# A change to a kernel

A Trainium2 kernel in raw Bass for eight cores. Each change is traced through the code before it is run; then its result is given, and at the end why.

## The inputs

From the reference program:

~~~python
kernel_name = 'mk_seq_postln_d1_jaxref_1024_168f1f'
def setup_inputs(seed: int = 0):
    np.random.seed(seed)
    _w = jnp.asarray
    def _L0_attn_setup():
        import jax, jax.numpy as jnp
        import numpy as np
        EMBED_DIM = 1024
        NUM_HEADS = 16
        HEAD_DIM = EMBED_DIM // NUM_HEADS
        def _kernel_exp(x):
            return jnp.exp(x - jnp.max(x, axis=-1, keepdims=True))
        key = jax.random.key(seed)
        ks = jax.random.split(key, 9)
        s = 1.0 / np.sqrt(EMBED_DIM)
        inp = {'x': jax.random.normal(ks[0], (4, 8192, EMBED_DIM), dtype=jnp.float32)}
        for i, name in enumerate(['q', 'k', 'v', 'o']):
            inp[f'W{name}'] = jax.random.uniform(ks[1 + 2 * i], (EMBED_DIM, EMBED_DIM), jnp.float32, -s, s)
            inp[f'b{name}'] = jax.random.uniform(ks[2 + 2 * i], (EMBED_DIM,), jnp.float32, -s, s)
        return inp
    _L0_attn_in = _L0_attn_setup()
    def _L0_ffn_setup():
        import jax, jax.numpy as jnp
        import numpy as np
        EPS = 1e-05
        def _quantize(W):
            gamma = jnp.mean(jnp.abs(W))
            return jnp.clip(jnp.round(W / (gamma + EPS)), -1.0, 1.0)
        key = jax.random.key(seed)
        k_x, k_w1, k_b1, k_w2, k_b2 = jax.random.split(key, 5)
        n_embd = 1024
        d_ff = 4 * n_embd
        B, S = (4, 4096)
        bound1 = 1.0 / np.sqrt(n_embd)
        bound2 = 1.0 / np.sqrt(d_ff)
        x = jax.random.normal(k_x, (B, S, n_embd), dtype=jnp.float32)
        W1 = jax.random.uniform(k_w1, (d_ff, n_embd), jnp.float32, -bound1, bound1)
        b1 = jax.random.uniform(k_b1, (d_ff,), jnp.float32, -bound1, bound1)
        W2 = jax.random.uniform(k_w2, (n_embd, d_ff), jnp.float32, -bound2, bound2)
        b2 = jax.random.uniform(k_b2, (n_embd,), jnp.float32, -bound2, bound2)
        return {'x': x, 'W1': W1, 'b1': b1, 'W2': W2, 'b2': b2}
    _L0_ffn_in = _L0_ffn_setup()
    _d = {
        "L0_attn_x": _L0_attn_in["x"],
        "L0_attn_Wq": _L0_attn_in["Wq"],
        "L0_attn_bq": _L0_attn_in["bq"],
        "L0_attn_Wk": _L0_attn_in["Wk"],
        "L0_attn_bk": _L0_attn_in["bk"],
        "L0_attn_Wv": _L0_attn_in["Wv"],
        "L0_attn_bv": _L0_attn_in["bv"],
        "L0_attn_Wo": _L0_attn_in["Wo"],
        "L0_attn_bo": _L0_attn_in["bo"],
        "L0_ffn_W1": _L0_ffn_in["W1"],
        "L0_ffn_b1": _L0_ffn_in["b1"],
        "L0_ffn_W2": _L0_ffn_in["W2"],
        "L0_ffn_b2": _L0_ffn_in["b2"],
    }
    _x0 = _d["L0_attn_x"]
    _d["L0_attn_x"] = jax.random.normal(jax.random.fold_in(jax.random.key(seed), 1), (16, 2048, 1024), dtype=_x0.dtype)
    del _x0
    return _d
~~~

## The kernel

This version passes the check below. Parts that the changes do not touch are left out, as marked.

~~~python
import numpy as np
import concourse.bass as bass
import concourse.mybir as mybir
from concourse.bass_utils import run_bass_kernel_spmd
from concourse.alu_op_type import AluOpType
F32 = mybir.dt.float32
BF16 = mybir.dt.bfloat16
F16 = mybir.dt.float16
F8 = mybir.dt.float8e4
AF = mybir.ActivationFunctionType
AX = mybir.AxisListType
OP = AluOpType
NCORES = 8
NSEQ = 2
S = 2048
D = 1024
H = 16
HD = 64
NP = 8
F4 = 4096
F4C = 32
NT = 16
NTT = NSEQ * NT
NG = 8
NJ = 16
NPAIR = NG * NJ
NS = 8
NU = 16
# ... lines 29 to 39 left out
AT_W = 1376
# ... lines 41 to 44 left out
AT_B1 = 66976
# ... lines 46 to 49 left out
B1_BANK = (0, 1, 2, 3, 0, 1, 3)
W2_B11, W2_T2, W2_T3, W2_T1, W2_N4, W2_B21, W2_B22, W2_B12 = range(8)
H_A11, H_S2, H_S3, H_S1, H_A22, H_A12, H_S4 = range(7)
# ... lines 53 to 58 stand in the diff
def slab_uses():
    per = ([], [])
    for c in range(4):
# ... lines 62 to 114 left out
    for P in range(NPAIR):
# ... lines 116 to 123 left out
def build_program():
# ... lines 125 to 128 left out
    wkT = nc.dram_tensor("wkT", [NP, 128, D], F32, kind="ExternalInput").ap()
    wvT = nc.dram_tensor("wvT", [NP, 128, D], F32, kind="ExternalInput").ap()
# ... lines 131 to 135 left out
    bvd = nc.dram_tensor("bvd", [D], F32, kind="ExternalInput").ap()
    bod = nc.dram_tensor("bod", [D], F32, kind="ExternalInput").ap()
    b1d = nc.dram_tensor("b1d", [128, F4C], F32, kind="ExternalInput").ap()
    b2d = nc.dram_tensor("b2d", [D], F32, kind="ExternalInput").ap()
# ... lines 140 to 146 stand in the diff
    hd = nc.dram_tensor("hd", [NG, 4, 2, 128, NJ, 128], F32, kind="Internal").ap()
    ksum_hbm = nc.dram_tensor("ksum_hbm", [NSEQ, D], F32, kind="Internal").ap()
    gam_hbm = nc.dram_tensor("gam_hbm", [3, 1], F32, kind="Internal").ap()
    def stack(at, end, specs):
        got, open_ = {}, []
        if at:
            g = nc.sbuf_tensor(f"pad{at}_{specs[0][0]}", [128, at // 4], F32)
            g.__enter__()
            open_.append(g)
        size = at
        for name, shape, dt in specs:
            g = nc.sbuf_tensor(name, shape, dt)
            got[name] = g.__enter__()
            open_.append(g)
            size += -(-int(np.prod(shape[1:])) * {F32: 4, BF16: 2, F16: 2, F8: 1}[dt] // 32) * 32
        assert size <= end, (specs[0][0], size, end)
        for g in reversed(open_):
            g.__exit__(None, None, None)
        return got
    def two(m, name):
        return [m[name + "0"], m[name + "1"]]
# ... lines 168 to 170 left out
    ident, b1_c, db1, thr, gsum2, epsc, ksrow, bmx, hs = (
# ... lines 172 to 231 left out
    wo, qb, qs, mh, ml = two(m, "wo"), two(m, "qb"), two(m, "qs"), m["mh"], m["ml"]
# ... lines 233 to 239 left out
    qh, ql = two(m, "qh"), two(m, "ql")
# ... lines 241 to 243 left out
    def q_parts(n, r):
        return (qh[r], ql[r]) if n else (qh_first[r], ql_first[r])
    m = stack(AT_RA, SB_END, [("bq_r", [128, D], F32), ("ksrep", [128, D], F32),
                              ("u2q", [128, 512], F32), ("u3q", [128, 512], F32),
                              ("qTh0", [128, NP, 128], BF16), ("qTh1", [128, NP, 128], BF16),
# ... lines 249 to 260 stand in the diff
    m = stack(AT_KV, AT_RA, [("wok0", [128, 2, D], BF16), ("wok1", [128, 2, D], BF16)])
    wok = two(m, "wok")
    def wo_at(si, pr):
# ... lines 264 to 284 stand in the diff
    boph.append(m["boph1"])
    bopl.append(m["bopl1"])
    vsl, vout, vscr = two(m, "vsl"), two(m, "vout"), m["vscr"]
# ... lines 288 to 322 left out
    PB = [ps(f"p{i}") for i in range(8)]
    p0, p1, p2, p3, p4, p5, p6, p7 = PB
    mbank = (p4, p5, p6, p7)
    def mk(name):
        g = nc.semaphore(name)
        h = g.__enter__()
        held.append(g)
        return h
    def mks(name, n):
        return [mk(f"{name}{i}") for i in range(n)]
    d_bkvq, d_b1o2 = mk("d_bkvq"), mk("d_b1o2")
    d_xa, d_xb, d_wkq, d_wvq, d_wsl = mks("d_xa", 2), mks("d_xb", 2), mks("d_wkq", 8), mks("d_wvq", 4), mks("d_wsl", 2)
# ... lines 335 to 341 stand in the diff
    d_a22, d_ra, d_rb = mks("d_a22", 2), mks("d_ra", 2), mks("d_rb", 2)
    d_oa, d_ob = mks("d_oa", 2), mks("d_ob", 2)
# ... lines 344 to 354 stand in the diff
    v_xs, v_xl = mk("v_xs"), mk("v_xl")
    v_gfin, v_bmx, v_thr, v_qlt, v_qt = mk("v_gfin"), mk("v_bmx"), mk("v_thr"), mk("v_qlt"), mk("v_qt")
    v_ke, v_ve, v_qe = mk("v_ke"), mk("v_ve"), mk("v_qe")
    v_km, v_qm, v_kva, v_kvb, v_ksr = (mk(f"v_{n}") for n in ("km", "qm", "kva", "kvb", "ksr"))
    v_kvt, v_ml, v_qd, v_qn, v_ql = (mk(f"v_{n}") for n in ("kvt", "ml", "qd", "qn", "ql"))
    v_o, v_ln1, v_db1, v_xt, v_xo, v_v2 = mk("v_o"), mk("v_ln1"), mk("v_db1"), mk("v_xt"), mk("v_xo"), mk("v_v2")
    v_f = mk("v_f")
# ... lines 362 to 372 left out
    def slab_free(kind, k, b):
# ... lines 374 to 378 left out
        kind, k = uses[b][n - 1]
# ... lines 380 to 399 left out
    def x_block(w, a):
        t, c = (xa, xb)[int(a[0]) - 1][w % 2], 4 * (int(a[1]) - 1)
        lo = xk[:] if a == "21" else xlo[:, {"11": 0, "12": 4, "22": 5}[a], :, :]
        return cut(t, "p c (t two) -> p c t two")[:, c:c + 4, :, 1], lo
    def x_landed(w):
        n = 16 * (w // 2 + 1 + w % 2)
        return (d_xa[w % 2], n), (d_xb[w % 2], n)
# ... lines 407 to 412 stand in the diff
    def sync_program(e):
        def load_x(w):
            si, i = divmod(w % NM, NS)
# ... lines 416 to 420 left out
        def load_quarter(w, p, n, buf, sem):
            src = wkT if w == "k" else wvT
# ... lines 423 to 463 left out
        def load_xt(n, r):
            if n:
                e.wait_ge(v_o, 2 * (2 * (n - 1) + r) + 2)
            t = token_tile(n, r)
            e.dma_start(out=xt[r][:], in_=xtm[t // NT, t % NT, :, :]).then_inc(d_xt[r], 16)
        def turn_q(n, r):
            hi, lo = q_parts(n, r)
            if n:
                e.wait_ge(t_o, 2 * (n - 1) + r + 1)
            e.wait_ge(s_qh, 2 * n + r + 1)
            e.dma_start_transpose(out=qTh[r][:], in_=hi[:]).then_inc(d_qt[r], 16)
            e.wait_ge(v_ql, 2 * n + r + 1)
            e.dma_start_transpose(out=qTl[r][:], in_=lo[:]).then_inc(d_qt[r], 16)
        def load_ksrep(si):
            e.wait_ge(d_kso, 16 * (si + 1))
            if si:
                e.wait_ge(v_qd, 4 * NT)
            e.dma_start(out=ksrep[:], in_=ksum_hbm[si, :][None, :].broadcast_to([128, D])).then_inc(d_ksr, 16)
        def load_w1(j):
            e.dma_start(out=w1s[:, j, :, :, :].rearrange("p o c f -> p o (c f)"),
# ... lines 484 to 498 stand in the diff
            e.dma_start(out=vsl[r][:], in_=w2r[m + NJ * r, :, :]).then_inc(d_vsl[r], 16)
        def h_src(u, q):
# ... lines 501 to 503 left out
        def load_rest(u):
# ... lines 505 to 508 left out
            e.dma_start(out=rb[u % 2][:], in_=x1bd[tb, :, :]).then_inc(d_rb[u % 2], 16)
            e.dma_start(out=ra[u % 2][:], in_=x1bd[ta, :, :]).then_inc(d_ra[u % 2], 16)
# ... lines 511 to 575 left out
        for b in range(2):
            e.wait_ge(d_w1t[b], 16 * NJ // 2)
# ... lines 578 to 582 left out
        for n in range(NM):
# ... lines 584 to 591 left out
                turn_q(0, 1)
            if n:
# ... lines 594 to 610 stand in the diff
        for P in range(NPAIR):
            g, j = divmod(P, NJ)
            if j == 0 and g + 1 < NG:
                load_quarters(g + 1)
            if P == 0:
                for k in range(8, NJ):
# ... lines 617 to 623 stand in the diff
            for k in w2steps[P]:
# ... lines 625 to 631 stand in the diff
            e.wait_ge(d_vst[b], 16 * NJ // 2)
            e.wait_ge(d_h11[b], 32)
# ... lines 634 to 641 left out
        for i in range(2, 7):
            e.wait_ge(t_p, 7 * (NJ * (NG - 1) - (-(i - 1) * 8192 // 3584)))
            load_w2op(i)
        e.wait_ge(t_p, 7 * NPAIR)
# ... lines 646 to 669 left out
    def tensor_program(e):
        def blocks(w, wt, name, base, counter):
            for k, (a, n, bank) in enumerate(BLOCKS):
# ... lines 673 to 680 left out
                for c in range(4):
# ... lines 682 to 688 left out
                    last = e.matmul(out, lo[:, c, :], wt[:, s, 0, c, :], start=False, stop=(c == 3),
# ... lines 690 to 692 left out
        def product(w, i, wt, bank, adds, first=None):
            hi = x_hi(w, i)
            for c in range(4):
# ... lines 696 to 700 left out
                last = e.matmul(bank[:, :], xlo[:, i, c, :], wt[:, i, 0, c, :], start=False, stop=(c == 3),
# ... lines 702 to 758 left out
        def kv(m):
# ... lines 760 to 765 left out
            for r in range(2):
                for h in range(H):
                    pr, a = divmod(h, 2)
                    off = (pr % 4) * VW
                    last = e.matmul(PB[4 + pr // 4][64 * a:64 * a + 64, off:off + VW],
# ... lines 771 to 773 left out
        def k_sums(si):
            e.wait_ge(v_kva, 16 * (si + 1))
            e.wait_ge(v_ve, n_ve(NS * (si + 1) - 1, 5))
            if si == 0:
                e.wait_ge(v_gfin, 3)
                e.wait_ge(v_bmx, 2)
            e.transpose(p7[0:8, 0:128], kvacc[si][:].rearrange("p (a b) -> p a b", b=VW)[:, :, HD],
                        ident[:]).then_inc(t_kst, 1)
        def kv_transposed(si, banks):
# ... lines 783 to 786 left out
            else:
                e.wait_ge(v_qe, 30)
            for rr in range(2):
                for k in range(4):
                    pr = 4 * rr + k
                    last = e.transpose(banks[rr][:, k * 128:(k + 1) * 128],
                                       kvd[:, pr * 128:pr * 128 + 128], ident[:])
                last.then_inc(t_kvt, 1)
        def merged(si, ks):
            e.wait_ge(v_kvt, 2 * si + 2)
            for k in ks:
                pr, hf = divmod(k, 2)
# ... lines 799 to 806 stand in the diff
                    e.wait_ge(d_wo6, 16 * (10 if si else 6))
                if hf == 0 and si == 0 and pr >= 6:
# ... lines 809 to 811 left out
                bank = mbank[k % 4]
                cols = slice(hf * 512, hf * 512 + 512)
                e.matmul(bank[:, :], kvTh[:, pr, :], wo_at(si, pr)[:, 0, cols], start=True, stop=False)
                e.matmul(bank[:, :], kvTh[:, pr, :], wo_at(si, pr)[:, 1, cols], start=False, stop=False)
                e.matmul(bank[:, :], kvTl[:, pr, :], wo_at(si, pr)[:, 0, cols], start=False, stop=True).then_inc(t_m, 1)
# ... lines 817 to 825 stand in the diff
                if n % NS == 0 and c in (0, NP - 1):
                    e.wait_ge(v_ml, 16 * si + (14 if c == 0 and r == 0 else 16))
                sp = c == NP - 1
                e.matmul(pa[:, :], qh[:, c, :], mh[:, c, 0:512], start=(c == 0), stop=False)
                e.matmul(pb[:, :], qh[:, c, :], mh[:, c, 512:1024], start=(c == 0), stop=False)
                e.matmul(pa[:, :], qh[:, c, :], ml[:, c, 0:512], start=False, stop=False)
                e.matmul(pb[:, :], qh[:, c, :], ml[:, c, 512:1024], start=False, stop=False)
# ... lines 833 to 850 stand in the diff
            for i in range(7):
                bank = banks[B1_BANK[i]]
                if i == 0:
                    if g == 0 and j % 4 == 0:
# ... lines 855 to 879 stand in the diff
                    e.wait_ge(v_f, 5 * P + 1)
# ... lines 881 to 892 stand in the diff
            banks = PB[4 * (u % 2):4 * (u % 2) + 4]
            ops = ((fA11, lA11, 1), (fS2, lS2, 3), (fS3, lS3, 3), (fS1, lS1, 4),
                   (fA22[u % 2], lA22, 5), (fA12, lA12, 6), (fS4, lS4, 7))
            for i in range(7):
                bank = banks[B2_BANK[i]]
# ... lines 898 to 907 left out
                elif i == 1:
                    if u < 2:
                        e.wait_ge(v_f, 5 * (NPAIR - 2 + u) + 4)
# ... lines 911 to 929 left out
                for c in range(NJ):
                    e.matmul(bank[:, :], hi[:, c, :], w2op(i)[:, c, :], start=(not adds and c == 0), stop=False, skip_group_check=adds)
                    last = e.matmul(bank[:, :], lo[:, c, :], w2op(i)[:, c, :], start=False, stop=(c == NJ - 1), skip_group_check=adds)
# ... lines 933 to 935 left out
        for m in range(1, NM):
            for i in range(7):
# ... lines 938 to 940 left out
                if i == 3 and m == NS:
                    e.wait_ge(v_ve, n_ve(NS - 1, 5))
                    e.wait_ge(v_gfin, 2)
                    e.wait_ge(g_con, 5)
                    e.transpose(p7[0:2, 0:128], absps[:, 64:66], ident[:]).then_inc(t_gam, 1)
                    e.wait_ge(v_bmx, 1)
                    e.transpose(p7[0:1, 128:256], absps[:, 72:73], ident[:]).then_inc(t_gam, 1)
# ... lines 948 to 954 left out
        for n in range(NM):
            for i in range(7):
                q_product(n, i)
                if i == 2:
                    if n == 0:
                        kv(NM - 1)
# ... lines 961 to 974 stand in the diff
                merged(1, range(8, 16))
            if n:
                o_proj(n - 1, 0)
                if n == 4:
                    kv_transposed(1, (p2, p3))
                o_proj(n - 1, 1)
# ... lines 981 to 993 stand in the diff
    def scalar_program(e):
        def w_hi(w, p, n):
# ... lines 996 to 1002 left out
            e.activation(dst[:, W_SLOT[n], 0, 2 * p:2 * p + 2, :], wbuf[w, p, n][:], AF.Identity).then_inc(s_wh, 1)
        def wq_hi(c, i):
# ... lines 1005 to 1015 left out
            src = (wsl[0][:, 0:512], wt2[:], wsl[0][:, 512:1024], wt1[:], wsl[1][:, 0:512], wt2[:],
# ... lines 1017 to 1040 left out
        def kv_hi(si):
# ... lines 1042 to 1046 left out
            banks = (p2, p3) if si else (p6, p7)
# ... lines 1048 to 1075 left out
        def v_c11(m):
            e.wait_ge(t_x, 7 * m + 5)
            e.wait_ge(t_kv, m)
            e.activation(v_heads(1, 0), p4[:, :].rearrange("p (a b) -> p a b", b=HD), AF.Identity).then_inc(s_v11, 1)
        def v_block(m, k):
# ... lines 1081 to 1083 left out
            e.activation(v_heads(1 - k % 2, k // 2), PB[4 + k][:, :].rearrange("p (a b) -> p a b", b=HD),
                         AF.Identity).then_inc(s_v11, 1)
        def q_start(n):
            e.wait_ge(t_x, 7 * (NM + n) + 1)
            if n:
                e.wait_ge(v_qe, 6 * n)
            else:
                e.wait_ge(t_kv, NM)
            e.activation(u2q[:], p0[:, :], AF.Identity).then_inc(s_qs1, 1)
        def q_exp(n, r):
            e.wait_ge(v_qm, 3 * (2 * n + r) + 3)
            e.activation(qs[r][:], qs[r][:], AF.Exp).then_inc(s_qexp, 1)
# ... lines 1096 to 1114 stand in the diff
            e.activation(junk[:], x1[b][:], AF.Identity, accum_out=lnt[:, b:b + 1]).then_inc(s_ln1, 1)
        def ln1_rest(n, b):
            k = 2 * n + b
            e.wait_ge(v_ln1, 2 * k + 2)
            e.activation(junk[:], x1[b][:], AF.Square, scale=D ** -0.5, bias=lnt[:, 4 + b:5 + b],
                         accum_out=lnt[:, 6 + b:7 + b]).then_inc(s_ln1, 1)
            e.wait_ge(s_ln1, 6 * k + 2)
            e.activation(lnt[:, 8 + b:9 + b], lnt[:, 6 + b:7 + b], AF.Ln, bias=epsc[:, 0:1]).then_inc(s_ln1, 1)
            e.wait_ge(s_ln1, 6 * k + 3)
            e.activation(lnt[:, 10 + b:11 + b], lnt[:, 8 + b:9 + b], AF.Exp, scale=-0.5).then_inc(s_ln1, 1)
            e.wait_ge(s_ln1, 6 * k + 4)
            e.activation(lnt[:, 12 + b:13 + b], lnt[:, 2 + b:3 + b], AF.Identity,
                         scale=lnt[:, 10 + b:11 + b]).then_inc(s_ln1, 1)
            e.wait_ge(s_ln1, 6 * k + 5)
# ... lines 1129 to 1146 stand in the diff
            if P >= 2:
                e.wait_ge(v_f, 5 * (P - 2) + 1)
            if P == 0:
# ... lines 1150 to 1152 left out
        def f1_rest(P):
            b, j = P % 2, P % NJ
            bt, jj = divmod(P, 4)
            e.wait_ge(t_p, 7 * P + 5)
# ... lines 1157 to 1160 left out
            e.wait_ge(v_f, 5 * P + 3)
            e.activation(st22[bt % 2][:, :, jj, :], st22[bt % 2][:, :, jj, :], AF.Relu,
                         bias=db1[:, j:j + 1]).then_inc(s_h22, 1)
            e.wait_ge(v_f, 5 * P + 4)
# ... lines 1165 to 1239 left out
        for n in range(NM):
# ... lines 1241 to 1248 left out
            if n >= 2:
                ln1_rest(n - 2, 1)
            if n == 1:
# ... lines 1252 to 1260 stand in the diff
            if n == 0:
                q_start(1)
                kv_hi(0)
# ... lines 1264 to 1278 left out
        x_operand_hi(0, 1)
        ln1_sum(NM - 2, 1)
# ... lines 1281 to 1302 stand in the diff
            if u:
                ln2_sums(u - 1)
# ... lines 1305 to 1307 left out
            e.activation(s1u[b][:], PB[4 * b][:, :], AF.Identity).then_inc(s_us1, 1)
# ... lines 1309 to 1312 left out
        e.activation(junk2[:], rb[1][:], AF.Identity, accum_out=lnt2[:, 1:2]).then_inc(s_ln2, 1)
# ... lines 1314 to 1321 left out
        e.activation(rb[1][:], rb[1][:], AF.Identity, bias=lnt2[:, 13:14], scale=lnt2[:, 11:12]).then_inc(s_ln2, 1)
# ... lines 1323 to 1341 left out
    def vector_program(e):
# ... lines 1343 to 1367 left out
        def x_lo(w, i):
# ... lines 1369 to 1374 left out
            if i in (0, 4, 5):
                x_ready(w)
                src = xb[w % 2][:, 4:8, :] if i == 5 else xa[w % 2][:, i:i + 4, :]
            else:
                e.wait_ge(v_xs, 4 * (w - 1) + {2: 1, 3: 2, 1: 3, 6: 4}[i])
                src = {2: xS3, 3: xS1, 1: xS2, 6: xS4}[i][:]
# ... lines 1381 to 1441 left out
        def wq_lo(c, i):
            n = 7 * c + i
            src = (wsl[0][:, 0:512], wt2[:], wsl[0][:, 512:1024], wt1[:], wsl[1][:, 0:512], wt2[:],
# ... lines 1445 to 1651 left out
        def kv_lo(si):
            banks = (p2, p3) if si else (p6, p7)
# ... lines 1654 to 1708 left out
        def q_norm(n, r):
            k = 2 * n + r
            e.wait_ge(s_qexp, k + 1)
            if n % NS == 0:
                e.wait_ge(d_ksr, 16 * (n // NS + 1))
# ... lines 1714 to 1716 left out
            e.tensor_reduce(one(den[r]), heads(prod), axis=AX.X, op=OP.add).then_inc(v_qd, 1)
            e.wait_ge(v_qd, 4 * k + 2)
            e.tensor_scalar(den[r][:], den[r][:], EPS_DEN, None, op0=OP.add).then_inc(v_qd, 1)
            e.wait_ge(v_qd, 4 * k + 3)
            e.reciprocal(den[r][:], den[r][:]).then_inc(v_qd, 1)
# ... lines 1722 to 1724 left out
        def q_lo(n, r):
            hi, lo = q_parts(n, r)
            e.wait_ge(s_qh, 2 * n + r + 1)
            e.tensor_tensor(lo[:], qs[r][:], hi[:], op=OP.subtract).then_inc(v_ql, 1)
        def o_out(n, r):
# ... lines 1730 to 1736 stand in the diff
                add(x1[r][:, cols], PB[4 + 2 * r + hf][:, :], xt[r][:, cols]).then_inc(v_o, 1)
        def ln1_mean(n, r):
            k = 2 * n + r
            e.wait_ge(s_ln1, 6 * k + 1)
            e.tensor_scalar(lnt[:, 2 + r:3 + r], lnt[:, r:r + 1], -1.0 / D, None, op0=OP.mult).then_inc(v_ln1, 1)
            e.tensor_scalar(lnt[:, 4 + r:5 + r], lnt[:, r:r + 1], -(D ** -1.5), None, op0=OP.mult).then_inc(v_ln1, 1)
        def x_operand(g, k):
            if k in (0, 1, 3, 6):
                if k == 0:
                    e.wait_ge(d_xq[0], 16 * (g + 1))
                    e.wait_ge(d_xq[1], 16 * (g + 1))
                    e.tensor_tensor(tT1[:], xq[1][:], xq[0][:], op=OP.subtract).then_inc(v_xt, 1)
                elif k == 1:
                    e.wait_ge(d_xq[3], 16 * (g + 1))
# ... lines 1751 to 1770 stand in the diff
            bt, jj = divmod(P, 4)
            k1, k64, k7, k5 = PB[4 * b:4 * b + 4]
# ... lines 1773 to 1776 left out
            e.wait_ge(t_p, 7 * P + 2)
            e.wait_ge(s_s1, P + 1)
            e.scalar_tensor_tensor(u2p[b][:], k64[:, 0:256], hs[:, 1:2], s1p[b][:], op0=OP.mult, op1=OP.add).then_inc(v_f, 1)
            e.wait_ge(t_p, 7 * P + 3)
            e.wait_ge(v_f, 5 * P + 1)
            e.scalar_tensor_tensor(u3p[b][:], k7[:, 0:256], hs[:, 1:2], u2p[b][:], op0=OP.mult, op1=OP.add).then_inc(v_f, 1)
            e.wait_ge(t_p, 7 * P + 4)
            e.wait_ge(v_f, 5 * P + 2)
# ... lines 1785 to 1788 left out
            e.scalar_tensor_tensor(st(st22), sq(k5), hs[:, 1:2], sq(u3p[b]), op0=OP.mult, op1=OP.add).then_inc(v_f, 1)
# ... lines 1790 to 2182 left out
        o_out(NM - 1, 1)
        for P in range(NPAIR):
            g, j = divmod(P, NJ)
# ... lines 2186 to 2194 stand in the diff
                if j == 4:
                    h_a11(0)
                elif j == 5:
# ... lines 2198 to 2242 left out
    def gpsimd_program(e):
# ... lines 2244 to 2246 left out
        def w1_sums(j):
# ... lines 2248 to 2250 left out
            e.tensor_tensor(qo[:, W1_S3, :], qo[:, W1_A11, :], qo[:, W1_A21, :], op=OP.subtract, saturate=False).then_inc(g_qc, 1)
            e.wait_ge(g_qc, 4 * j + 1)
            e.tensor_tensor(qo[:, W1_S2, :], qo[:, W1_S1, :], qo[:, W1_A11, :], op=OP.subtract, saturate=False).then_inc(g_qc, 1)
            e.wait_ge(g_qc, 4 * j + 3)
            e.tensor_tensor(qo[:, W1_S4, :], qo[:, W1_A12, :], qo[:, W1_S2, :], op=OP.subtract, saturate=False).then_inc(g_qc, 1)
            e.wait_ge(g_qc, 4 * j + 4)
            e.dma_start(out=w1t[j, :, :, :], in_=qo[:, 1:8, :]).then_inc(d_w1t[j % 2], 16)
        def xt_bias(n, r):
            e.wait_ge(d_xt[r], 16 * (n + 1))
            if n == 0:
                e.wait_ge(d_b1o2, 32)
                e.wait_ge(t_m, 1)
            e.tensor_tensor(xt[r][:], xt[r][:], bo_r[:], op=OP.add).then_inc(g_xt, 1)
# ... lines 2264 to 2273 stand in the diff
                e.wait_ge(d_b1o2, 48)
            e.wait_ge(d_rb[b], 16 * (u // 2 + 1))
            e.tensor_tensor(rb[b][:], rb[b][:], b2_r[:], op=OP.add).then_inc(g_res, 1)
# ... lines 2277 to 2285 left out
        e.memset(ident[:], 0.0).then_inc(g_con, 1)
# ... lines 2287 to 2319 left out
        for n in range(NM):
            more = n + 1 < NM
            if more:
                xt_bias(n + 1, 0)
            store_x1(n, 0)
# ... lines 2325 to 2332 stand in the diff
                    m = k // 8
                    e.wait_ge(v_v2, k + 1)
# ... lines 2335 to 2340 left out
        for u in range(NU):
            ta, tb = tiles(u)
            b = u % 2
            last = u == NU - 1
            e.wait_ge(s_ln2, 8 * u + (5 if last else 7))
            e.dma_start(out=out[tb // NT, tb % NT, :, :], in_=rb[b][:]).then_inc(d_ob[b], 16)
            e.wait_ge(s_ln2, 8 * u + (12 if last else 8))
            cols = slice(0, 512 if last else D)
            e.dma_start(out=out[ta // NT, ta % NT, :, cols], in_=ra[b][:, cols]).then_inc(d_oa[b], 16)
            if u + 2 < NU:
                add_b2(u + 2)
        for b in range(2):
# ... lines 2353 to 2359 stand in the diff
            e.wait_ge(d_h22[b], 16 * NPAIR // 8)
            e.wait_ge(d_vst[b], 16 * NJ // 2)
            e.wait_ge(d_w1t[b], 16 * NJ // 2)
            e.wait_ge(d_wos[b], 16 * NP // 2)
# ... lines 2364 to 2367 left out
    with nc.Block() as block:
        @block.sync
        def _(e):
            sync_program(e)
        @block.tensor
        def _(e):
            tensor_program(e)
        @block.vector
        def _(e):
            vector_program(e)
        @block.scalar
        def _(e):
            scalar_program(e)
        @block.gpsimd
        def _(e):
# ... lines 2383 to 2422 left out
~~~

## The check

Each version is built for the chip and then run in the instruction-level simulator with its race detector on. The run must end, and the outputs must be finite and agree with the reference within bounds. A version can fail by a data race, a semaphore race, a deadlock, NaN or inf, wrong values, a read of memory that it has not written, or a refusal by the build. The simulator fills memory that was never written with NaN and refuses most reads of bytes that still belong to an earlier tile.

## Change 1, to the kernel above

~~~diff
--- before.py
+++ after.py
@@ -53,6 +53,7 @@
 B2_BANK = (0, 1, 2, 3, 1, 0, 3)
 NQOP = 8 * NJ
 NM = 16
+NPROD = 7
 VW = HD + 1
 VPB = -(-H * VW * 4 // 32) * 32
 GAM_NEAR = 14
@@ -140,7 +141,6 @@
     out = nc.dram_tensor("out", [NSEQ, NT, 128, D], F32, kind="ExternalOutput").ap()
     w1t = nc.dram_tensor("w1t", [NJ, 128, 7, 512], F8, kind="Internal").ap()
     w2t = nc.dram_tensor("w2t", [7, 128, NJ, 512], F8, kind="Internal").ap()
-    x1td = nc.dram_tensor("x1td", [NG, 128, NP, 512], F32, kind="Internal").ap()
     wqd = nc.dram_tensor("wqd", [7, 128, 2, 4, 512], BF16, kind="Internal").ap()
     wod = nc.dram_tensor("wod", [NP, 128, 2, D], BF16, kind="Internal").ap()
     x1bd = nc.dram_tensor("x1bd", [NTT, 128, D], F32, kind="Internal").ap()
@@ -249,12 +249,12 @@
                               ("qTl0", [128, NP, 128], BF16), ("qTl1", [128, NP, 128], BF16),
                               ("bo_r", [128, D], F32), ("xt0", [128, D], F32), ("xt1", [128, D], F32),
                               ("x10", [128, D], F32), ("x11", [128, D], F32),
-                              ("x1T0", [128, NP, 128], F32), ("x1T1", [128, NP, 128], F32),
+                              ("spare0", [128, D], F32), ("spare1", [128, D], F32),
                               ("kvTh", [128, NP, 128], BF16), ("kvTl", [128, NP, 128], BF16),
                               ("junk", [128, D], BF16), ("nma0", [128, H], F32), ("nma1", [128, H], F32),
                               ("den0", [128, H], F32), ("den1", [128, H], F32), ("lnt", [128, 16], F32)])
     bq_r, ksrep, bo_r, u2q, u3q = (m[n] for n in ("bq_r", "ksrep", "bo_r", "u2q", "u3q"))
-    qTh, qTl, xt, x1, x1T, nm, den = (two(m, n) for n in ("qTh", "qTl", "xt", "x1", "x1T", "nma", "den"))
+    qTh, qTl, xt, x1, nm, den = (two(m, n) for n in ("qTh", "qTl", "xt", "x1", "nma", "den"))
     kvTh, kvTl, junk, lnt = (m[n] for n in ("kvTh", "kvTl", "junk", "lnt"))
     m = stack(AT_RA + 32768, SB_END, [(f"wox{i}", [128, 2, D], BF16) for i in range(4)])
     wox = [m[f"wox{i}"] for i in range(4)]
@@ -264,21 +264,23 @@
         if si == 0:
             return wox[pr - 2] if 2 <= pr < 6 else wo[pr % 2]
         return (wo[0], wo[1], wok[0], wok[1])[pr % 4]
-    m = stack(AT_W, AT_B1, [("xq0", [128, 4, 256], F32), ("xq1", [128, 4, 256], F32),
-                             ("xq2", [128, 4, 256], F32), ("xq3", [128, 4, 256], F32),
-                             ("tT1", [128, 4, 256], F32), ("tT2", [128, 4, 256], F32),
-                             ("tT3", [128, 4, 256], F32), ("tN4", [128, 4, 256], F32),
-                             ("boph0", [128, 7, 4, 256], BF16), ("bopl0", [128, 7, 4, 256], F16),
+    m = stack(AT_W, AT_B1, [("xq0", [128, 2, 512], F32), ("xq1", [128, 2, 512], F32),
+                             ("xq2", [128, 2, 512], F32), ("xq3", [128, 2, 512], F32),
+                             ("tT1", [128, 2, 512], F32), ("tT2", [128, 2, 512], F32),
+                             ("tN4", [128, 2, 512], F32),
+                             ("xth0", [128, 1024], BF16), ("xth1", [128, 1024], BF16),
+                             ("boph0", [128, 7, 8, 128], BF16), ("bopl0", [128, 7, 8, 128], F16),
                              ("s1p0", [128, 256], F32), ("s1p1", [128, 256], F32),
                              ("u2p0", [128, 256], F32), ("u2p1", [128, 256], F32)])
     xq = [m[f"xq{i}"] for i in range(4)]
-    tT1, tT2, tT3, tN4 = m["tT1"], m["tT2"], m["tT3"], m["tN4"]
+    tT1, tT2, tN4, xth = m["tT1"], m["tT2"], m["tN4"], two(m, "xth")
     boph, bopl, s1p, u2p = [m["boph0"]], [m["bopl0"]], two(m, "s1p"), two(m, "u2p")
     m = stack(AT_B1, AT_RB, [("w1s", [128, NJ, 7, 4, 128], F8),
-                               ("u3p0", [128, 256], F32), ("u3p1", [128, 256], F32)])
-    w1s, u3p = m["w1s"], two(m, "u3p")
+                               ("u3p0", [128, 256], F32), ("u3p1", [128, 256], F32),
+                               ("xtl0", [128, 1024], F16), ("xtl1", [128, 1024], F16)])
+    w1s, u3p, xtl = m["w1s"], two(m, "u3p"), two(m, "xtl")
     m = stack(AT_RB, SB_END, [(f"st{q}{b}", [128, 2, 4, 128], F32) for q in (11, 12, 21, 22) for b in (0, 1)] +
-              [("boph1", [128, 7, 4, 256], BF16), ("bopl1", [128, 7, 4, 256], F16),
+              [("boph1", [128, 7, 8, 128], BF16), ("bopl1", [128, 7, 8, 128], F16),
                ("vsl0", [128, D], F32), ("vsl1", [128, D], F32),
                ("vout0", [128, 8, 512], F8), ("vout1", [128, 8, 512], F8), ("vscr", [128, D], F8)])
     st11, st12, st21, st22 = (two(m, f"st{q}") for q in (11, 12, 21, 22))
@@ -335,7 +337,7 @@
     d_wqs, d_wos, d_wo = mks("d_wqs", 4), mks("d_wos", 2), mks("d_wo", 2)
     d_wo6, d_gsl, d_wop = mk("d_wo6"), mks("d_gsl", 2), mks("d_wop", 2)
     d_xt, d_gam, d_gamb, d_kso, d_ksr = mks("d_xt", 2), mk("d_gam"), mk("d_gamb"), mk("d_kso"), mk("d_ksr")
-    d_w1t, d_x1t, d_x1b = mks("d_w1t", 2), mks("d_x1t", 2), mks("d_x1b", 2)
+    d_w1t, d_x1b = mks("d_w1t", 2), mks("d_x1b", 2)
     d_w1, d_xq, d_vsl, d_vst = mks("d_w1", 4), mks("d_xq", 4), mks("d_vsl", 2), mks("d_vst", 2)
     d_h11, d_h12, d_h21, d_h22 = mks("d_h11", 2), mks("d_h12", 2), mks("d_h21", 2), mks("d_h22", 2)
     d_w2, d_a11, d_a21, d_a12 = mks("d_w2", 4), mk("d_a11"), mk("d_a21"), mk("d_a12")
@@ -344,11 +346,11 @@
     d_qt = d_gsl
     g_con, g_qc, g_xt, g_res = mk("g_con"), mk("g_qc"), mk("g_xt"), mk("g_res")
     t_k, t_x, t_kv, t_gam, t_kst = mk("t_k"), mk("t_x"), mk("t_kv"), mk("t_gam"), mk("t_kst")
-    t_kvt, t_m, t_o, t_x1 = mk("t_kvt"), mk("t_m"), mk("t_o"), mk("t_x1")
+    t_kvt, t_m, t_o, d_xh, d_xl = mk("t_kvt"), mk("t_m"), mk("t_o"), mks("d_xh", 2), mks("d_xl", 2)
     t_p, t_u = mk("t_p"), mk("t_u")
     s_wh, s_qwh, s_woh, s_gam, s_kexp = mk("s_wh"), mk("s_qwh"), mk("s_woh"), mk("s_gam"), mk("s_kexp")
     s_ks1, s_vs1, s_v11, s_qs1 = mk("s_ks1"), mk("s_vs1"), mk("s_v11"), mk("s_qs1")
-    s_kvt, s_mh, s_qexp, s_qh, s_x1T, s_ln1 = (mk(f"s_{n}") for n in ("kvt", "mh", "qexp", "qh", "x1T", "ln1"))
+    s_kvt, s_mh, s_qexp, s_qh, s_ln1 = (mk(f"s_{n}") for n in ("kvt", "mh", "qexp", "qh", "ln1"))
     s_s1, s_h11, s_h21, s_h22, s_xo = mk("s_s1"), mk("s_h11"), mk("s_h21"), mk("s_h22"), mk("s_xo")
     s_us1, s_ln2 = mk("s_us1"), mk("s_ln2")
     v_wt, v_wlo, v_qwt, v_qwl, v_wol = mk("v_wt"), mk("v_wlo"), mk("v_qwt"), mk("v_qwl"), mk("v_wol")
@@ -407,6 +409,15 @@
     X_NEED = (1, 3, 3, 4, 5, 6, 7)
     def token_tile(n, r):
         return 2 * n + 1 - r
+    def operand(g, i):
+        k = NPROD * g + i
+        return k, k % 2, 16 * (k // 2 + 1)
+    X_LO = (2, 4, 5, 7, 8, 9, 10)
+    def hi_slots(g):
+        return (2, 4, 6, 8, 10, 12, 13) if g == 0 else (1, 3, 5, 7, 9, 11, 13)
+    def lo_slots(g):
+        return (3, 5, 7, 9, 11, 13, 14) if g == 0 else (2, 4, 6, 8, 10, 12, 14)
+    SUM_SLOTS = (1, 2, 4, 8)
     def tiles(u):
         g, s = divmod(u, 2)
         return 4 * g + s, 4 * g + 2 + s
@@ -484,15 +495,24 @@
                         in_=w1t[j, :, :, :]).then_inc(d_w1[j // 4], 16)
         def load_quarters(g):
             for b in range(2):
-                e.wait_ge(d_x1t[b], 16 * (2 * g + 2))
+                e.wait_ge(d_x1b[b], 16 * (2 * g + 2))
             if g:
                 e.wait_ge(v_xo, 7 * g)
             else:
                 e.wait_ge(t_x, 7 * 2 * NM)
             for i in range(4):
                 dh, th = divmod(i, 2)
-                e.dma_start(out=xq[i][:], in_=x1td[g, :, 4 * dh:4 * dh + 4, 256 * th:256 * th + 256]
+                t = 4 * g + 2 * th
+                e.dma_start(out=xq[i][:], in_=x1bd[t:t + 2, :, 512 * dh:512 * dh + 512].rearrange("s p d -> p s d")
                             ).then_inc(d_xq[i], 16)
+        def turn_x(g, i):
+            k, b, _ = operand(g, i)
+            if g >= 2:
+                e.wait_ge(t_p, 7 * NJ * (g - 1))
+            e.wait_ge(s_xo, k + 1)
+            e.dma_start_transpose(out=boph[g % 2][:, i, :, :], in_=xth[b][:]).then_inc(d_xh[b], 16)
+            e.wait_ge(v_xo, k + 1)
+            e.dma_start_transpose(out=bopl[g % 2][:, i, :, :], in_=xtl[b][:]).then_inc(d_xl[b], 16)
         def load_w2_slab(m, r):
             if m:
                 e.wait_ge(v_v2, 8 * (m - 1) + 2 + 2 * r)
@@ -594,17 +614,23 @@
                 turn_q(n, 0)
                 load_xt(n, 0)
                 turn_q(n, 1)
-                load_xt(n, 1)
+                if n < NM - 1:
+                    load_xt(n, 1)
             if n == NS:
                 load_wo(1, range(4, NP))
             if n == NS - 1:
                 load_ksrep(1)
             if n == 6:
                 load_wo(1, range(4))
+        turn_x(0, 0)
         for r in range(2):
             e.wait_ge(d_qt[r], QT0 + 32 * NM)
         for j in range(4):
             load_w1(j)
+        turn_x(0, 1)
+        load_xt(NM - 1, 1)
+        for i in range(2, 7):
+            turn_x(0, i)
         e.wait_ge(t_o, 2 * NM)
         for j in range(4, 8):
             load_w1(j)
@@ -617,7 +643,6 @@
                     load_w1(k)
             if P == 3:
                 for b in range(2):
-                    e.wait_ge(d_x1t[b], 16 * NT)
                     e.wait_ge(d_x1b[b], 16 * NT)
                 load_w2_slab(0, 0)
                 load_w2_slab(0, 1)
@@ -625,7 +650,11 @@
                 mm, step = divmod(k, 8)
                 if mm + 1 < NJ and step in (2, 4):
                     load_w2_slab(mm + 1, step // 2 - 1)
-        e.wait_ge(v_xo, 7 * NG)
+            if g + 1 < NG and j in lo_slots(g):
+                turn_x(g + 1, lo_slots(g).index(j))
+        for b in range(2):
+            e.wait_ge(d_xh[b], 8 * NPROD * NG)
+            e.wait_ge(d_xl[b], 8 * NPROD * NG)
         e.wait_ge(t_p, 7 * NJ * (NG - 1))
         e.wait_ge(v_v2, NQOP)
         for b in range(2):
@@ -799,8 +828,6 @@
                 n = 16 * si + k
                 if si and k in (0, 2):
                     e.wait_ge(v_o, 4 * (NS - 1) + k + 2)
-                elif si and k == 8:
-                    e.wait_ge(s_x1T, 4 * NS)
                 if k >= 4:
                     e.wait_ge(v_ml, n - 3)
                 if k == 0:
@@ -817,9 +844,7 @@
         def o_proj(n, r):
             si = n // NS
             e.wait_ge(d_qt[r], QT0 + 32 * (n + 1))
-            if 1 <= n <= NM - 2:
-                e.wait_ge(s_x1T, 4 * (n - 1) + 2 * r + 2)
-            elif n == NM - 1:
+            if n:
                 e.wait_ge(v_o, 4 * (n - 1) + 2 * r + 2)
             pa, pb, qh, ql = PB[4 + 2 * r], PB[5 + 2 * r], qTh[r], qTl[r]
             for c in range(NP):
@@ -833,18 +858,6 @@
                 e.matmul(pa[:, :], ql[:, c, :], mh[:, c, 0:512], start=False, stop=sp)
                 last = e.matmul(pb[:, :], ql[:, c, :], mh[:, c, 512:1024], start=False, stop=sp)
             last.then_inc(t_o, 1)
-        def x1_transposed(n, r, banks):
-            e.wait_ge(s_ln1, 6 * (2 * n + r + 1))
-            if n == NS - 1:
-                e.wait_ge(v_ml, 24)
-            elif n == NM - 2:
-                e.wait_ge(v_qe, 6 * NM)
-            for rr in range(2):
-                for k in range(4):
-                    c = 4 * rr + k
-                    last = e.transpose(banks[rr][:, k * 128:(k + 1) * 128],
-                                       x1[r][:, c * 128:(c + 1) * 128], ident[:])
-                last.then_inc(t_x1, 1)
         def ffn1(P):
             g, j = divmod(P, NJ)
             banks = PB[4 * (P % 2):4 * (P % 2) + 4]
@@ -855,25 +868,16 @@
                         e.wait_ge(d_w1[j // 4], 64)
                     if P == 0:
                         e.wait_ge(v_qe, 6 * NM)
-                        e.wait_ge(s_x1T, 4 * (NM - 2) + 2)
                     elif P == 1:
                         e.wait_ge(v_o, 4 * NM)
                     else:
                         e.wait_ge(s_h11, P - 1)
                 elif i == 1 and P >= 2:
                     e.wait_ge(v_f, 5 * (P - 2) + 4)
-                elif i == 2:
-                    if P == 0:
-                        e.wait_ge(s_x1T, 4 * (NM - 1))
-                    elif P in (2, 4):
-                        e.wait_ge(s_x1T, 4 * (NM - 1) + P - 1)
-                    elif P >= 3:
-                        e.wait_ge(v_f, 5 * (P - 2) + 2)
-                elif i == 3:
-                    if P in (2, 4):
-                        e.wait_ge(s_x1T, 4 * (NM - 1) + P)
-                    elif P >= 3:
-                        e.wait_ge(v_f, 5 * (P - 2) + 5)
+                elif i == 2 and P >= 2:
+                    e.wait_ge(v_f, 5 * (P - 2) + 2)
+                elif i == 3 and P >= 2:
+                    e.wait_ge(v_f, 5 * (P - 2) + 5)
                 elif i == 4:
                     e.wait_ge(s_s1, P + 1)
                 elif i == 5:
@@ -881,12 +885,14 @@
                 elif i == 6:
                     e.wait_ge(v_f, 5 * P + 3)
                 if j == 0:
-                    e.wait_ge(v_xo, 7 * g + i + 1)
+                    _, b, n = operand(g, i)
+                    e.wait_ge(d_xh[b], n)
+                    e.wait_ge(d_xl[b], n)
                 adds = i in (4, 6)
                 for c in range(4):
-                    e.matmul(bank[:, 0:256], w1s[:, j, i, c, :], boph[g % 2][:, i, c, :],
+                    e.matmul(bank[:, 0:256], w1s[:, j, i, c, :], boph[g % 2][:, i, c::4, :],
                              start=(not adds and c == 0), stop=False, skip_group_check=adds)
-                    last = e.matmul(bank[:, 0:256], w1s[:, j, i, c, :], bopl[g % 2][:, i, c, :],
+                    last = e.matmul(bank[:, 0:256], w1s[:, j, i, c, :], bopl[g % 2][:, i, c::4, :],
                                     start=False, stop=(c == 3), skip_group_check=adds)
                 last.then_inc(t_p, 1)
         def ffn2(u):
@@ -961,14 +967,8 @@
                 elif i == 3:
                     if n == 1:
                         kv_transposed(0, (p6, p7))
-                elif i == 4:
-                    if n == 0:
-                        k_sums(1)
-                    elif n >= 2:
-                        x1_transposed(n - 2, 0, (p4, p5))
-                elif i == 5:
-                    if n >= 2:
-                        x1_transposed(n - 2, 1, (p6, p7))
+                elif i == 4 and n == 0:
+                    k_sums(1)
             if n == 1:
                 merged(0, range(16))
             if n == NS + 1:
@@ -981,13 +981,8 @@
             if n == NS:
                 merged(1, range(8))
         o_proj(NM - 1, 0)
-        x1_transposed(NM - 2, 0, (p0, p1))
-        x1_transposed(NM - 2, 1, (p2, p3))
         o_proj(NM - 1, 1)
         for P in range(NPAIR):
-            if P in (2, 4):
-                e.wait_ge(v_f, 5 * (P - 2) + 5)
-                x1_transposed(NM - 1, P // 2 - 1, (p2, p3))
             ffn1(P)
         for u in range(NU):
             ffn2(u)
@@ -1096,19 +1091,6 @@
         def q_hi(n, r):
             e.wait_ge(v_qn, 2 * n + r + 1)
             e.activation(q_parts(n, r)[0][:], qs[r][:], AF.Identity).then_inc(s_qh, 1)
-        def x1_turned(n, r):
-            if n < NM - 2:
-                banks = PB[4 + 2 * r:6 + 2 * r]
-            elif n == NM - 2:
-                banks = PB[2 * r:2 * r + 2]
-            else:
-                banks = (p2, p3)
-            for rr in range(2):
-                e.wait_ge(t_x1, 4 * n + 2 * r + rr + 1)
-                if n:
-                    e.wait_ge(d_x1t[r], 16 * n)
-                e.activation(x1T[r][:, 4 * rr:4 * rr + 4, :].rearrange("p a b -> p (a b)"), banks[rr][:, :],
-                             AF.Identity).then_inc(s_x1T, 1)
         def ln1_sum(n, b):
             k = 2 * n + b
             e.wait_ge(v_o, 2 * k + 2)
@@ -1129,18 +1111,16 @@
             e.activation(x1[b][:], x1[b][:], AF.Identity, bias=lnt[:, 12 + b:13 + b],
                          scale=lnt[:, 10 + b:11 + b]).then_inc(s_ln1, 1)
         def x_operand_hi(g, i):
-            src = (xq[0], tT2, tT3, tT1, xq[2], tN4, xq[3])[i]
-            if i == 0:
-                e.wait_ge(d_xq[0], 16 * (g + 1))
-                if g >= 2:
-                    e.wait_ge(t_p, 7 * NJ * (g - 1))
-            elif i == 4:
-                e.wait_ge(d_xq[2], 16 * (g + 1))
-            elif i == 6:
-                e.wait_ge(d_xq[3], 16 * (g + 1))
+            src = (xq[0], tT2, xq[1], tT1, xq[2], tN4, xq[3])[i]
+            k = NPROD * g + i
+            if i in (0, 4, 6):
+                e.wait_ge(d_xq[(0, 0, 0, 0, 2, 0, 3)[i]], 16 * (g + 1))
             else:
                 e.wait_ge(v_xt, 4 * g + (0, 2, 3, 1, 0, 4, 0)[i])
-            e.activation(boph[g % 2][:, i, :, :], src[:], AF.Identity).then_inc(s_xo, 1)
+            if k >= 2:
+                _, b, n = operand(*divmod(k - 2, NPROD))
+                e.wait_ge(d_xh[b], n)
+            e.activation(xth[k % 2][:], src[:].rearrange("p s d -> p (s d)"), AF.Identity).then_inc(s_xo, 1)
         def f1_start(P):
             b = P % 2
             e.wait_ge(t_p, 7 * P + 1)
@@ -1252,9 +1232,6 @@
                 q_hi(0, 0)
                 m_hi(0, range(16))
                 q_hi(0, 1)
-            if n >= 2:
-                x1_turned(n - 2, 0)
-                x1_turned(n - 2, 1)
             if n == NS + 1:
                 m_hi(1, range(8, 16))
             q_exp(n, 0)
@@ -1281,22 +1258,17 @@
         ln1_rest(NM - 2, 1)
         for i in range(2, 7):
             x_operand_hi(0, i)
-        x1_turned(NM - 2, 0)
         ln1_sum(NM - 1, 0)
         ln1_rest(NM - 1, 0)
-        x1_turned(NM - 2, 1)
         for P in range(NPAIR):
             g, j = divmod(P, NJ)
-            if P in (2, 4):
-                x1_turned(NM - 1, P // 2 - 1)
             f1_start(P)
             if P == 0:
                 ln1_sum(NM - 1, 1)
             elif P == 1:
                 ln1_rest(NM - 1, 1)
-            late = 3 if g == 0 else 0
-            if g + 1 < NG and j - late in (2, 4, 6, 7, 8, 9, 10):
-                x_operand_hi(g + 1, (2, 4, 6, 7, 8, 9, 10).index(j - late))
+            if g + 1 < NG and j in hi_slots(g):
+                x_operand_hi(g + 1, hi_slots(g).index(j))
             f1_rest(P)
         for u in range(NU):
             b = u % 2
@@ -1730,7 +1702,6 @@
             e.wait_ge(t_o, 2 * n + r + 1)
             e.wait_ge(g_xt, 2 * n + r + 1)
             if n:
-                e.wait_ge(t_x1, 4 * (n - 1) + 2 * r + 2)
                 e.wait_ge(d_x1b[r], 16 * n)
             for hf in range(2):
                 cols = slice(512 * hf, 512 * hf + 512)
@@ -1751,20 +1722,20 @@
                     e.wait_ge(v_xt, 4 * g + 1)
                     e.tensor_tensor(tT2[:], xq[3][:], tT1[:], op=OP.subtract).then_inc(v_xt, 1)
                 elif k == 3:
-                    e.tensor_tensor(tT3[:], xq[3][:], xq[1][:], op=OP.subtract).then_inc(v_xt, 1)
+                    e.tensor_tensor(xq[1][:], xq[3][:], xq[1][:], op=OP.subtract).then_inc(v_xt, 1)
                 else:
                     e.wait_ge(d_xq[2], 16 * (g + 1))
                     e.wait_ge(v_xt, 4 * g + 2)
                     e.tensor_tensor(tN4[:], xq[2][:], tT2[:], op=OP.subtract).then_inc(v_xt, 1)
             else:
-                i = (2, 4, 5, 7, 8, 9, 10).index(k)
-                src = (xq[0], tT2, tT3, tT1, xq[2], tN4, xq[3])[i]
-                e.wait_ge(s_xo, 7 * g + i + 1)
-                if g == 1 and i == 4:
-                    for b in range(2):
-                        e.wait_ge(d_x1b[b], 16 * NT)
-                        e.wait_ge(d_x1t[b], 16 * NT)
-                e.tensor_tensor(bopl[g % 2][:, i, :, :], src[:], boph[g % 2][:, i, :, :],
+                i = X_LO.index(k)
+                src = (xq[0], tT2, xq[1], tT1, xq[2], tN4, xq[3])[i]
+                n = NPROD * g + i
+                e.wait_ge(s_xo, n + 1)
+                if n >= 2:
+                    _, b, count = operand(*divmod(n - 2, NPROD))
+                    e.wait_ge(d_xl[b], count)
+                e.tensor_tensor(xtl[n % 2][:], src[:].rearrange("p s d -> p (s d)"), xth[n % 2][:],
                                 op=OP.subtract).then_inc(v_xo, 1)
         def f1_out(P):
             b = P % 2
@@ -2186,9 +2157,10 @@
             f1_out(P)
             if P == 0:
                 ln1_mean(NM - 1, 1)
-            late = 3 if g == 0 else 0
-            if g + 1 < NG and 2 <= j - late <= 12:
-                x_operand(g + 1, j - late - 2)
+            if g + 1 < NG and j in SUM_SLOTS:
+                x_operand(g + 1, (0, 1, 3, 6)[SUM_SLOTS.index(j)])
+            if g + 1 < NG and j in lo_slots(g):
+                x_operand(g + 1, X_LO[lo_slots(g).index(j)])
             for k in w2steps[P]:
                 quant_w2(k)
             if g == NG - 1:
@@ -2264,10 +2236,6 @@
         def store_x1(n, r):
             e.wait_ge(s_ln1, 6 * (2 * n + r + 1))
             e.dma_start(out=x1bd[token_tile(n, r), :, :], in_=x1[r][:]).then_inc(d_x1b[r], 16)
-        def store_x1T(n, r):
-            t = token_tile(n, r)
-            e.wait_ge(s_x1T, 4 * n + 2 * r + 2)
-            e.dma_start(out=x1td[t // 4, :, :, 128 * (t % 4):128 * (t % 4) + 128], in_=x1T[r][:]).then_inc(d_x1t[r], 16)
         def add_b2(u):
             b = u % 2
             if u == 0:
@@ -2325,8 +2293,6 @@
             if more:
                 xt_bias(n + 1, 1)
             store_x1(n, 1)
-            store_x1T(n, 0)
-            store_x1T(n, 1)
         for P in range(NPAIR):
             for k in w2steps[P]:
                 if k % 8 == 7:
@@ -2353,7 +2319,6 @@
             e.wait_ge(d_oa[b], 16 * NU // 2)
             e.wait_ge(d_ob[b], 16 * NU // 2)
             e.wait_ge(d_x1b[b], 16 * NT)
-            e.wait_ge(d_x1t[b], 16 * NT)
             e.wait_ge(d_h11[b], 16 * NPAIR // 8)
             e.wait_ge(d_h12[b], 16 * NPAIR // 8)
             e.wait_ge(d_h21[b], 16 * NPAIR // 8)
~~~

### Trace

1. Hunks in order.
- `NPROD = 7`; `x1td`, `d_x1t`, `t_x1` and `s_x1T` go.
- `x1T` becomes `spare`, same bytes. `xq`/`tT*` become `[128, 2, 512]`, `tT3` goes, `xth` (BF16) and `xtl` (F16) arrive, `boph`/`bopl` become `[128, 7, 8, 128]`.
- `operand`, `X_LO`, the slot helpers and `d_xh`/`d_xl` are new.
- Sync: `load_quarters` reads `x1bd`; `turn_x` transposes `xth`/`xtl` into `boph`/`bopl`; `load_xt(NM - 1, 1)` moves.
- Tensor: PE transposes and their waits go; `ffn1` waits `d_xh`/`d_xl` and reads `c::4`.
- Scalar: `x_operand_hi` writes `xth`, waiting `d_xh`. Vector: sum 3 goes into `xq[1]`, the low parts of `x_operand` go to `xtl`, and slots move. GpSimd drops `store_x1T`.

2. Space. AT_W block: 1376 + 4·4096 + 3·4096 + 2·2048 + 2·14336 + 4·1024 = 66912, and AT_B1 is 66976, so it fits by 64 bytes. The AT_B1 block grows by 4096, to 66976 + 57344 + 2048 + 4096 = 130464. `AT_RB` is left out. The AT_RB block takes 78848 bytes, so a base as high as about 134144 would still fit under 208 KiB. Whether `xtl` aliases a live Q-phase buffer also rests on unseen constants, so no finding follows.

3. Layout. `xth` column s·512 + c·128 + p lands, after the block transpose, at `boph[p, i, 4s + c, token]`. `c::4` picks blocks c and c + 4, so s = 0, 1: 256 tokens in tile order 4g + 2·th + s. `load_quarters` fetches `x1bd[t:t + 2]` with that t, and dh picks the 512 features. The values are right. The moving operand is now `[128, 2, 128]` against `bank[:, 0:256]`, 256 columns each; the Trainium skill does not say that the builder wants equal ranks.

4. DMA transposes. The Trainium skill's DMA page requires HWDGE, a 2-byte dtype, partitions a multiple of 16 and an SBUF destination; BF16 and F16 `[128, 1024]` from sync satisfy that. It also warns of two transposing streams; `turn_q` and `turn_x` share the SP stream, and no printed line transposes by DMA elsewhere.

5. Semaphore counts. For k = 55, b = 1 and n = 16·28 = 448; the final wait is 8·7·8 = 448. Two increments in flight on one `d_xh[b]`? `turn_x` k needs `s_xo` k + 1, and hi k needs `d_xh` of k − 2, so there is one at a time. For `d_xl`, lo k waits for k − 2 likewise.

6. In-place `xq[1]`. T1 reads it at k = 0, T3 overwrites it at k = 3 on the same engine, behind the wait for `v_xt` 4g + 1 at k = 1, and hi 2 waits `v_xt` 4g + 3. lo 2 waits `s_xo`, hence after the write too. The reload waits `v_xo` 7·g. Closed.

7. Removed tensor waits. `o_proj` n now waits `v_o` 4(n−1)+2r+2, the evacuation of both of its banks. `merged(1, ...)` at k = 8 waits `v_ml` 21, which covers k = 4 on p4. `ffn1` P = 2 waits `v_f` 2 and 5 for p2 and p3. P = 0 has `v_qe` 96, P = 1 has `v_o` 64. No bank is left open.

8. boph1 over Q-phase memory. The old vector wait on `d_x1b` at g = 1, i = 4 is gone. Sync at P = 3 waits `d_x1b[b]` 16·NT before `turn_x(1, 0)`, whose slot is 3, so every boph1/bopl1 write follows the x1 stores. For reuse at g ≥ 2, `turn_x` waits `t_p` 7·16·(g − 1).

9. Reuse of `xth`. It has two readers: the DMA in `turn_x`, and vector in `e.tensor_tensor(xtl[n % 2][:], ..., xth[n % 2][:]`. The writer, hi k, waits only for `d_xh` of k − 2. The sync order inside `turn_x` is wait `s_xo`, hi transpose, then `e.wait_ge(v_xo, k + 1)`. So `d_xh` of k − 2 says nothing about lo k − 2. Does something else order that read before the overwrite?

10. Main loop. g = 0: hi 6 at slot 13 reuses the buffer of operand 4, whose lo is at slot 11. On scalar, `f1_rest(12)` comes before, and it waits `v_f` 5·12 + 3, produced by `f1_out(12)` after slot 11's `x_operand` on vector's strict FIFO. The other gaps are three slots: hi 2 at 6, lo 0 at 3. At a group change, hi 0 of the next group at slot 1 follows lo 5 at 12 or 13. The loop is closed by `f1_rest`.

11. Prologue. Scalar runs `for i in range(2, 7): x_operand_hi(0, i)` with no `f1` work between.
- hi 2 waits `v_xt` 3; if vector takes its k in order, lo 0 (k = 2) is before T3, so that is covered.
- hi 4 waits `d_xq[2]` and `d_xh[0]` ≥ 32. The transpose of operand 2 follows `turn_x(0, 1)`, which waited `v_xo` 2. lo 2 is `v_xo` 3, so it is not covered.
- hi 5 waits `v_xt` 4, which does follow lo 2, but hi 4 has already been issued.
- hi 6 waits `d_xq[3]` and `d_xh[0]` ≥ 48. Sync has by then seen `v_xo` 4 in `turn_x(0, 3)`. lo 4 is `v_xo` 5, waiting for `s_xo` 5 and `d_xl[0]` 32. No edge leads from lo 4 to hi 6.
So scalar's write of `xth[0]` and vector's read of it are unordered. In time the transpose has a fixed cost of about 2 µs, and lo takes about 1 µs once it starts, so the values may often survive; the order is still absent.

12. Could unseen vector lines add the edge for hi 6? Scalar would have to wait for something after lo 4, and its printed waits between hi 4 and hi 6 are `v_xt` 4, `d_xh` and `d_xq`. T4 is k = 6 and lo 4 is k = 8 in `X_LO`. Vector's placement of the prologue operands is left out, but only a call order unlike the k numbering would change this.

13. Deadlock. Scalar's hi 6 now depends on lo 3 through sync. If vector held `ln1_mean(NM - 1, 0)` ahead of lo 3, a cycle would arise; that placement is left out. `load_xt(NM - 1, 1)` waits `v_o` 60, which `ln1_sum(NM - 2, 1)` also needs before hi 2. In the loop, lo at slot j needs hi at an earlier slot, and hi needs `turn_x` from about three slots back. No printed cycle exists.

14. Weighing. Layout, counts, banks and the boph1 guard hold. The fault that the printed lines show is the `xth` overwrite in the group 0 prologue, where only the DMA reader is awaited. A detector that follows ordering edges should report it on every schedule, before any wrong value. Deadlock in unseen vector order and `xtl` aliasing are lesser risks. The forecast is a data race on `xth`.

Verdict before the run: it fails with a data race (chance of passing: 30 in 100).

### Result

The version failed with a data race.

~~~text
RaceCondition: Single-core race (core 0)
WRITE(xth1) without proper synchronization with prior op READ(xth1) which is DVE instruction #1381, but this WRITE is only synchronized with DVE instructions through #1380.
Prior Instruction I-23718 : DVE TensorTensor out=[dt.float16@xtl1_set:[[1024, 128], [1, 1024]]] in=[dt.float32@tT2_set:[[1024, 128], [1, 1024]], dt.bfloat16@xth1_set:[[1024, 128], [1, 1024]]] op=AluOpType.subtract  update:S[v_xo]++1
Current Instruction I-28087 : ACT Activation out=[dt.bfloat16@xth1_set:[[1024, 128], [1, 1024]]] in=[dt.float32@tT1_set:[[1024, 128], [1, 1024]], 0, 1, 0] func=ActivationFunctionType.Identity  update:S[s_xo]++1
~~~

## Trying a fix

Steps 9 and 11 found the missing edge. The message hits hi 3: scalar copies `tT1` into `xth1` while lo 1 (`tT2`, DVE #1381, `v_xo` 2) may still read it. `d_xh` counts only the transpose. Every hi k must also await `v_xo` k - 1.

~~~diff
--- before.py
+++ after.py
@@ -1120,4 +1120,5 @@
             if k >= 2:
                 _, b, n = operand(*divmod(k - 2, NPROD))
+                e.wait_ge(v_xo, k - 1)
                 e.wait_ge(d_xh[b], n)
             e.activation(xth[k % 2][:], src[:].rearrange("p s d -> p (s d)"), AF.Identity).then_inc(s_xo, 1)
~~~

`v_xo` k - 1 is the increment of lo k - 2, the vector reader of the same buffer, so with `d_xh` both readers are awaited for every k. In the loop that lo sits at an earlier slot, so no cycle arises there. The risk is the group 0 prologue: if the left-out vector order puts `ln1_mean(NM - 1, 0)` before lo 4, hi 6 deadlocks. A hidden race over aliased memory is also possible. Passing is likelier than not. Chance of passing: 70 in 100.

The patched version passed the check.

The run confirms that the added wait cures the race without a deadlock; the patched version was not run on a chip. "Every hi k must also await" is too wide: hi 0 and hi 1 of group 0 have no predecessor, and the main loop already has the order through `f1_rest`, so the wait is redundant there. In the prologue scalar gives up running ahead of the subtract of k - 2.

## Why change 1 failed

The rule comes from the code and the message: a slot may be rewritten only when all its readers have finished, and a completion count of one reader stands for another only if it is ordered after it. In the earlier kernel each operand had its own `boph` slot, and its rewrite two groups later waited for `t_p`, which followed matmuls that had awaited `v_xo`.

A chip is exposed too: the Trainium skill's overview calls unsynchronised access by independent engines a real hazard. If the write wins, the low part is wrong; the transpose latency may often hide it (not run).

The trace in hindsight. Steps 9 and 11 decided it: the missing edge from the vector read of `xth` is the reported one. Step 11 skipped the pair the message names, operand 3 over operand 1 in `xth[1]`: operand 3 awaits `v_xt` 1 and `d_xh[1]` 16, and the earlier `v_xt` 3 likely reaches only the sum before that subtract. It also left operand 5's own pair unchecked: `v_xt` 4 follows lo 2, while lo 3 is what counts and comes later by `X_LO`. Steps 11 and 12 rested on the unseen vector call order. The patched version settles, in the simulator only, the `xtl` aliasing doubt of step 2, the rank doubt of step 3 and the deadlock doubt of step 13; it has none of them.

To carry over. When a change makes a buffer rotate over two slots and gives it a DMA reader beside a compute reader, check that the next writer is ordered after both, by a wait of its own or through another chain of waits, and walk every reuse in the prologue, where no main-loop wait supplies the order.
